# A change to a kernel

A Trainium2 kernel in Tile for eight cores. Each change is traced through the code before it is run; then its result is given, and at the end why.

## The inputs

From the reference program:

~~~python
kernel_name = 'mk_adaln_d1_jaxref_r8_9622e4'
~~~

The reference program's inputs, by name, type and shape, before any split over the cores:

~~~text
L0_attn_input: bfloat16 [8, 512, 128]
L0_attn_qkv: bfloat16 [128, 3, 16, 64]
L0_attn_q_bias: bfloat16 [16, 64]
L0_attn_positional: bfloat16 [32, 16, 64]
L0_attn_out_kernel: bfloat16 [1024, 128]
L0_attn_out_bias: bfloat16 [128]
L0_ffn_Wg: bfloat16 [128, 16]
L0_ffn_bg: bfloat16 [16]
L0_ffn_W1: bfloat16 [16, 128, 512]
L0_ffn_b1: bfloat16 [16, 512]
L0_ffn_W2: bfloat16 [16, 512, 128]
L0_ffn_b2: bfloat16 [16, 128]
L0_c: bfloat16 [8, 128]
L0_wmod: bfloat16 [128, 768]
~~~

## The kernel

This version passes the check below.

~~~python
import contextlib
import numpy as np
import ml_dtypes
import concourse.bass as bass
import concourse.tile as tile
from concourse import mybir
from concourse.kernels.custom_comms.operand import DstId, remote_transfer
from concourse.libnrt import PhysicalAddress, get_dma_mask_from_physical, logical_to_physical_core_id
BF = mybir.dt.bfloat16
F16 = mybir.dt.float16
F32 = mybir.dt.float32
I32 = mybir.dt.int32
ALU = mybir.AluOpType
AF = mybir.ActivationFunctionType
AX = mybir.AxisListType
S, D, NH, HS, NF = 512, 128, 16, 64, 32
NE, HID, CAP = 16, 512, 256
NT = 4
SLOT = 32
NOV = 15
NSLOT = 1024
QS = float((3.0 * D * HS * NH) ** -0.25)
OS = float((NH * HS * D) ** -0.25)
KAPPA = float(np.sqrt(2.0) * NF ** -0.5 * HS ** -0.5)
MAGIC = 12582912.0
OFF = [0, 512, 896, 1152]
UNITS = [[0], [1], [2, 3]]
def input_shard_spec():
    b = ("core_a", "core_b", "hbm")
    return {"L0_attn_input": (b, None, None), "L0_c": (b, None)}
def _tables():
    pos = np.arange(S, dtype=np.float64)[:, None]
    idx = np.arange(NF)[None, :]
    ang = pos * 1250 ** (-(idx // 2 * 2) / NF)
    sn, cs = np.sin(ang).T, np.cos(ang).T
    even = (np.arange(NF) % 2 == 0)[:, None]
    key = np.where(even, sn, cs)
    t1 = np.where(even, -cs, cs) * (KAPPA * QS)
    t2 = sn * (KAPPA * QS)
    one = np.ones((64, S))
    ta = np.concatenate([one, t1, t2])
    tb = np.concatenate([t1, t2, one])
    swap = np.zeros((128, 32))
    swap[np.arange(32), np.arange(32) ^ 1] = 1
    small = np.concatenate([np.eye(128), swap, np.triu(np.ones((128, 128)), 1)], axis=1)
    bf = ml_dtypes.bfloat16
    return small.astype(bf), np.concatenate([ta, tb], axis=1).astype(bf), np.concatenate([key, key]).astype(bf)
def kernel(tc, ins, outs):
    nc = tc.nc
    V, A, G, T, SY = nc.vector, nc.scalar, nc.gpsimd, nc.tensor, nc.sync
    out = outs[0]
    pid = G.partition_id()
    tabs = _tables()
    smalld = nc.inline_tensor(tabs[0], name="tsmall")
    rotd = nc.inline_tensor(tabs[1], name="trot")
    keyd = nc.inline_tensor(tabs[2], name="tkey")
    with (
        tc.tile_pool(name="sb", bufs=1) as sb,
        tc.tile_pool(name="wk", bufs=2) as wk,
        contextlib.ExitStack() as stack,
    ):
        ps = stack.enter_context(tc.tile_pool(name="ps", bufs=1, space=bass.MemoryType.PSUM))
        def pS():
            return ps.tile([128, 2, 512], F32, name="pS", tag="S", bufs=2)
        def pSb():
            return ps.tile([128, 512], BF, name="pSb", tag="S", bufs=2)
        def pO(shape=(128, 512), dt=F32):
            return ps.tile(list(shape), dt, name="pO", tag="O", bufs=1)
        def pT(dt=F32, n=512):
            return ps.tile([128, n], dt, name="pT", tag="T", bufs=3)
        def tl(shape, dt, name):
            return sb.tile(shape, dt, name=name)
        warm = tl([128, 512], BF, "warm")
        V.memset(warm[:], 1.0)
        ones = warm[:, 0:128]
        scr = tl([128, 1], F32, "scr")
        A.activation(scr[:], warm[:, 0:1], AF.Exp)
        x = tl([128, NT, D], BF, "x")
        SY.dma_start(out=x[:], in_=ins["L0_attn_input"][0].rearrange("(t p) d -> p t d", p=128))
        cT = tl([128, 1], BF, "cT")
        A.dma_start(out=cT[:], in_=ins["L0_c"][:, :].rearrange("o d -> d o"))
        tab = tl([128, 288], BF, "tab")
        SY.dma_start(out=tab[:], in_=smalld[:, :])
        wmod = tl([128, 768], BF, "wmod")
        A.dma_start(out=wmod[:], in_=ins["L0_wmod"][:, :])
        qkv = tl([128, 3, 1024], BF, "qkv")
        def ldqkv(i):
            SY.dma_start(out=qkv[:, i, :], in_=ins["L0_attn_qkv"][:, i].rearrange("d n h -> d (n h)"))
        ldqkv(0)
        posn = tl([32, 1024], BF, "posn")
        A.dma_start(out=posn[:], in_=ins["L0_attn_positional"][:, :, :].rearrange("f n h -> f (n h)"))
        qbr = tl([8, 128], BF, "qbr")
        A.dma_start(out=qbr[:], in_=ins["L0_attn_q_bias"][:, :].rearrange("(g a) h -> g (a h)", a=2))
        ldqkv(1)
        rot = tl([128, 2, 512], BF, "rot")
        SY.dma_start(out=rot[:].rearrange("p a b -> p (a b)"), in_=rotd[:, :])
        NK = 3
        KA = [tl([128, 512], BF, f"KA{s}") for s in range(NK)]
        KB = [tl([128, 512], BF, f"KB{s}") for s in range(NK)]
        for s in range(NK):
            SY.dma_start(out=KA[s][64:128, :], in_=keyd[:, :])
            SY.dma_start(out=KB[s][0:64, :], in_=keyd[:, :])
            if s == 0:
                ldqkv(2)
        xr = tl([128, NT, D], BF, "xr")
        ob = tl([128, D], BF, "ob")
        wo = tl([128, 8, D], BF, "wo")
        wg = tl([128, NE], BF, "wg")
        bg = tl([1, NE], BF, "bg")
        b1 = tl([128, HID], BF, "b1")
        G.memset(b1[:], 0.0)
        b2 = tl([NE, D], BF, "b2")
        w1 = tl([128, NE, 512], BF, "w1")
        w2 = tl([128, NE, 4, D], BF, "w2")
        def ldlate(g):
            if g == 0:
                SY.dma_start(out=ob[:], in_=ins["L0_attn_out_bias"][:].unsqueeze(0).to_broadcast([128, D]))
                SY.dma_start(out=wo[:], in_=ins["L0_attn_out_kernel"][:, :].rearrange("(g p) d -> p g d", p=128))
            elif g == 1:
                SY.dma_start(out=xr[:], in_=ins["L0_attn_input"][0].rearrange("(p t) d -> p t d", t=NT))
                SY.dma_start(out=wg[:], in_=ins["L0_ffn_Wg"][:, :])
                SY.dma_start(out=bg[:], in_=ins["L0_ffn_bg"][:].unsqueeze(0))
            elif g == 2:
                for k in range(4):
                    SY.dma_start(out=b1[32 * k:32 * k + NE, :], in_=ins["L0_ffn_b1"][:, :])
                SY.dma_start(out=b2[:], in_=ins["L0_ffn_b2"][:, :])
        def ldw(i):
            e0 = (i % 4) * 4
            if i < 4:
                SY.dma_start(out=w1[:, e0:e0 + 4, :], in_=ins["L0_ffn_W1"][e0:e0 + 4].rearrange("e d h -> d e h"))
            else:
                SY.dma_start(out=w2[:, e0:e0 + 4].rearrange("p e a b -> p e (a b)"), in_=ins["L0_ffn_W2"][e0:e0 + 4].rearrange("e (p c) d -> p e (c d)", c=4))
        ident = tab[:, 0:128]
        swap = tab[:, 128:160]
        triS = tab[:, 160:288]
        V1 = tl([128, NT, NH, 65], BF, "V1")
        G.memset(V1[:, :, :, 64:65], 1.0)
        onesf = tl([128, 16], F32, "onesf")
        G.memset(onesf[:], 1.0)
        half = tl([128, NT], F32, "half")
        G.memset(half[:], -0.5)
        fb = tl([1, 1], F32, "fb")
        G.memset(fb[:], 255.5)
        ioi = tl([128, NSLOT], I32, "ioi")
        G.iota(ioi[:], pattern=[[1, NSLOT]], base=0, channel_multiplier=0)
        pidi = tl([128, 8], I32, "pidi")
        G.iota(pidi[:], pattern=[[128, 8]], base=0, channel_multiplier=1)
        def moments(src, nm, mid=None, rs=None, fill=None):
            st = wk.tile([128, NT, 6], F32, name="st" + nm, tag="lnst")
            mv = wk.tile([128, NT, 2], F32, name="mv" + nm, tag="lnmv")
            if rs is None:
                rs = tl([128, NT], F32, "rs" + nm)
            ve = wk.tile([128, NT], F32, name="ve" + nm, tag="lnve")
            def stat(t):
                V.bn_stats(st[:, t, :], src(t))
            def aggr(t):
                V.bn_aggr(mv[:, t, :], st[:, t, :])
            def power(h):
                c = slice(2 * h, 2 * h + 2)
                V.tensor_scalar(ve[:, c], mv[:, c, 1], 1e-5, None, op0=ALU.add)
                G.tensor_tensor(rs[:, c], ve[:, c], half[:, c], op=ALU.pow)
            stat(0)
            stat(1)
            if mid is not None:
                mid()
            stat(2)
            aggr(0)
            aggr(1)
            stat(3)
            power(0)
            if fill is not None:
                fill()
            aggr(2)
            aggr(3)
            power(1)
            return mv, rs
        ET = mybir.EngineType
        man = tc.manual_schedule(engines={ET.PE, ET.Activation, ET.DVE, ET.Pool, ET.SP})
        man.__enter__()
        pw0 = pS()
        for _ in range(7):
            T.matmul(pw0[:, 0, :], lhsT=ones, rhs=warm[:], start=True, stop=True)
        th = tl([128, 1], F32, "th")
        A.activation(th[:], cT[:], AF.Tanh, scale=0.5)
        xh = tl([128, NT, D], BF, "xh")
        pidmi = tl([128, 1], I32, "pidmi")
        sl = tl([128, 1], F32, "sl")
        sil = tl([128, 1], BF, "sil")
        def silu():
            V.tensor_scalar(sl[:], th[:], 1.0, 0.5, op0=ALU.add, op1=ALU.mult)
            V.tensor_tensor(sil[:], sl[:], cT[:], op=ALU.mult)
        mva, rsa = moments(lambda t: x[:, t, :], "a", fill=silu)
        pm = pT()
        for k in range(6):
            T.matmul(pm[:, k:k + 1], lhsT=wmod[:, k * 128:(k + 1) * 128], rhs=sil[:], start=True, stop=True)
        modc = tl([128, 6], F32, "modc")
        ca1 = tl([128, 2], F32, "ca1")
        def xhat(t):
            V.tensor_scalar(xh[:, t, :], x[:, t, :], mva[:, t, 0:1], rsa[:, t:t + 1], op0=ALU.subtract, op1=ALU.mult)
        V.tensor_scalar(pidmi[:], pidi[:, 0:1], 31, None, op0=ALU.bitwise_and)
        xhat(0)
        xhat(1)
        V.tensor_copy(modc[:], pm[:, 0:6])
        xhat(2)
        xhat(3)
        V.tensor_scalar(ca1[:, 0:1], modc[:, 1:2], 1.0, None, op0=ALU.add)
        V.tensor_scalar(ca1[:, 1:2], modc[:, 4:5], 1.0, None, op0=ALU.add)
        WQ = [tl([128, 8, 128], BF, f"WQ{ab}") for ab in range(2)]
        wqv = qkv[:, 0, :].rearrange("p (g a c) -> p g a c", a=2, c=64)
        G.tensor_copy(WQ[0][:, :, 0:64], wqv[:, :, 0, :])
        G.tensor_copy(WQ[1][:, :, 64:128], wqv[:, :, 1, :])
        iof = tl([128, NSLOT], F16, "iof")
        io16 = tl([128, 16], F32, "io16")
        rev16 = tl([128, 16], F32, "rev16")
        e32 = tl([128, 16], F32, "e32")
        e32m = tl([128, 16], F32, "e32m")
        pidf = tl([128, 8], F32, "pidf")
        E = tl([128, NSLOT], BF, "E")
        lmask = tl([128, 16], F32, "lmask")
        identh = tl([128, 128], F16, "identh")
        ctx = tl([128, 16], F32, "ctx")
        sbc = tl([128, 1], BF, "sbc")
        cvec = tl([128, 16], F32, "cvec")
        pidm = tl([128, 1], F32, "pidm")
        rmask = tl([128, 8], F32, "rmask")
        G.tensor_copy(iof[:, 0:512], ioi[:, 0:512])
        G.tensor_copy(iof[:, 512:1024], ioi[:, 512:1024])
        G.tensor_copy(io16[:], ioi[:, 0:16])
        G.tensor_scalar(rev16[:], io16[:], -1.0, 16.0, op0=ALU.mult, op1=ALU.add)
        G.tensor_scalar(e32[:], io16[:], 32.0, -1.0, op0=ALU.mult, op1=ALU.add)
        G.tensor_scalar(e32m[:], io16[:], 32.0, -480.0, op0=ALU.mult, op1=ALU.add)
        G.tensor_copy(pidf[:], pidi[:])
        G.tensor_copy(pidm[:], pidmi[:])
        G.tensor_scalar(E[:, 0:512].rearrange("p (a b) -> p a b", b=SLOT), io16[:].unsqueeze(2).to_broadcast([128, 16, SLOT]), pidm[:, 0:1], None, op0=ALU.is_equal)
        G.memset(lmask[:, 0:8], 1.0)
        G.memset(lmask[:, 8:16], 0.0)
        G.tensor_copy(rmask[:], lmask[:, bass.ds(8 - pid, 8)])
        G.memset(ctx[:, 0:1], 0.0)
        ptq = pO((128, 1024), BF)
        wqT = tl([128, 8, 128], BF, "wqT")
        for g in range(8):
            T.transpose(ptq[:, g * 128:(g + 1) * 128], qkv[:, 0, g * 128:(g + 1) * 128], ident)
        A.copy(wqT[:, 0:4, :].rearrange("p a b -> p (a b)"), ptq[:, 0:512])
        ptp = pT(BF, 512)
        for g in range(8):
            T.transpose(ptp[:, g * 64:g * 64 + 32], posn[:, g * 128:(g + 1) * 128], ident[0:32, 0:32])
            T.transpose(ptp[:, g * 64 + 32:g * 64 + 64], posn[:, g * 128:(g + 1) * 128], swap[0:32, :])
        posT = tl([128, 8, 64], BF, "posT")
        A.copy(posT[:].rearrange("p a b -> p (a b)"), ptp[:])
        ptr = pT(BF, 512)
        for t in range(NT):
            T.transpose(ptr[:, t * 128:(t + 1) * 128], xh[:, t, :], ident)
        V.tensor_copy(wqT[:, 4:8, :].rearrange("p a b -> p (a b)"), ptq[:, 512:1024])
        hT = tl([128, S], BF, "hT")
        V.tensor_scalar(hT[:], ptr[:], ca1[:, 0:1], modc[:, 0:1], op0=ALU.mult, op1=ALU.add)
        pw = [pS(), pS()]
        for ab in range(2):
            r = slice(ab * 64, ab * 64 + 64)
            for g in range(8):
                T.matmul(pw[ab][:, 0, g * 64:(g + 1) * 64], lhsT=wqT[r, g, :], rhs=posT[r, g, :], start=True, stop=True)
        pqb = pT(BF, 512)
        T.transpose(pqb[:, 0:8], qbr[:], ident[0:8, 0:8])
        qbc = tl([128, 8], BF, "qbc")
        V.tensor_copy(qbc[:], pqb[:, 0:8])
        A.copy(WQ[0][:, :, 64:128], pw[0][:, 0, :].rearrange("p (g c) -> p g c", g=8))
        V.tensor_copy(WQ[1][:, :, 0:64], pw[1][:, 0, :].rearrange("p (g c) -> p g c", g=8))
        bc = tl([128, 2, 8], F32, "bc")
        def qbias():
            V.tensor_scalar(bc[0:64, 0, :], qbc[0:64, :], 1.0 / QS, None, op0=ALU.mult)
            V.tensor_scalar(bc[64:128, 1, :], qbc[64:128, :], 1.0 / QS, None, op0=ALU.mult)
            pcb = pO()
            for g in range(8):
                T.matmul(pcb[64:128, g:g + 1], lhsT=posT[0:64, g, :], rhs=qbc[0:64, g:g + 1], start=True, stop=True)
                T.matmul(pcb[0:64, 8 + g:9 + g], lhsT=posT[64:128, g, :], rhs=qbc[64:128, g:g + 1], start=True, stop=True)
            V.tensor_scalar(bc[64:128, 0, :], pcb[64:128, 0:8], 1.0 / QS, None, op0=ALU.mult)
            V.tensor_scalar(bc[0:64, 1, :], pcb[0:64, 8:16], 1.0 / QS, None, op0=ALU.mult)
        KSC = QS * QS / 8.0
        def proj_v(t, hf, eng):
            pv_ = pT()
            T.matmul(pv_[:], lhsT=hT[:, t * 128:(t + 1) * 128], rhs=qkv[:, 2, hf * 512:(hf + 1) * 512], start=True, stop=True)
            eng(V1[:, t, hf * 8:(hf + 1) * 8, 0:64], pv_[:].rearrange("p (n h) -> p n h", h=64))
        def proj_q1(g, ab):
            pq = pT()
            T.matmul(pq[:], lhsT=WQ[ab][:, g, :], rhs=hT[:], start=True, stop=True)
            q = wk.tile([128, S], BF, name=f"Q{ab}", tag=f"Q{ab}", bufs=2)
            V.scalar_tensor_tensor(q[:], pq[:], bc[:, ab, g:g + 1], rot[:, ab, :], op0=ALU.add, op1=ALU.mult)
            return q
        def proj_k(g, direct):
            s = g % NK
            pk = pT()
            T.matmul(pk[:], lhsT=qkv[:, 1, g * 128:(g + 1) * 128], rhs=hT[:], start=True, stop=True)
            if direct:
                A.mul(KA[s][0:64, :], pk[0:64, :], KSC)
                A.mul(KB[s][64:128, :], pk[64:128, :], KSC)
            else:
                k2 = wk.tile([128, S], BF, name="k2", tag="k2", bufs=2)
                A.mul(k2[:], pk[:], KSC)
                SY.dma_start(out=KA[s][0:64, :], in_=k2[0:64, :])
                SY.dma_start(out=KB[s][64:128, :], in_=k2[64:128, :])
        oT = tl([128, 8, S], BF, "oT")
        rinv = tl([128, 8, NT, 2], F32, "rinv")
        def newPT():
            return wk.tile([128, 2, 1280], BF, name="PT", tag="PT", bufs=2)
        def score_unit(g, Q, PT, u, negm=None):
            K = (KA[g % NK], KB[g % NK])
            sp = pS()
            n = 0
            for j in u:
                w = S - 128 * j
                for ab in range(2):
                    T.matmul(sp[:, ab, n:n + w], lhsT=K[ab][:, j * 128:(j + 1) * 128], rhs=Q[ab][:, j * 128:S], start=True, stop=negm is None)
                    if negm is not None:
                        T.matmul(sp[:, ab, n:n + w], lhsT=ident[0:2, ab:ab + 1].to_broadcast([2, 128]), rhs=negm[:, j * 128:S], start=False, stop=True)
                n += w
            o0 = OFF[u[0]]
            A.activation(PT[:, :, o0:o0 + n], sp[:, :, 0:n], AF.Exp)
            for j in u:
                blk = PT[:, :, OFF[j]:OFF[j] + 128]
                G.affine_select(blk, blk, pattern=[[0, 2], [1, 128]], compare_op=ALU.is_ge, fill=0.0, base=0, channel_multiplier=-1)
        def newON():
            return wk.tile([128, NT, 128], BF, name="oN", tag="oN", bufs=2)
        def pv_half(g, PT, oN, b, tag="O"):
            o = ps.tile([128, 2, 2, 65], F32, name="pv", tag=tag, bufs=2 if tag == "S" else 1)
            for ii in range(2):
                i = 2 * b + ii
                for ab in range(2):
                    for j in range(i + 1):
                        c0 = OFF[j] + (i - j) * 128
                        T.matmul(o[:, ii, ab, :], lhsT=PT[:, ab, c0:c0 + 128], rhs=V1[:, j, 2 * g + ab, :], start=(j == 0), stop=(j == i))
            norm_half(rinv[:, g, 2 * b:2 * b + 2, :], o, oN, b)
        def norm_half(ri, o, oN, b):
            V.reciprocal(ri, o[:, :, :, 64])
            dst = oN[:, 2 * b:2 * b + 2, :].rearrange("p i (a h) -> p i a h", a=2)
            V.tensor_tensor(dst, o[:, :, :, 0:64], ri.unsqueeze(3).to_broadcast([128, 2, 2, 64]), op=ALU.mult)
        def transp(g, oN, engs):
            pt = pT(BF, 512)
            n = len(engs)
            for h in range(n):
                i0, i1 = h * NT // n, (h + 1) * NT // n
                for i in range(i0, i1):
                    T.transpose(pt[:, i * 128:(i + 1) * 128], oN[:, i, :], ident)
                dst = oT[:, g, i0 * 128:i1 * 128]
                engs[h](dst, pt[:, i0 * 128:i1 * 128])
        def gates_a():
            pg = pT()
            for i, k in enumerate((2, 5)):
                T.matmul(pg[:, i * 128:(i + 1) * 128], lhsT=sil[:].to_broadcast([128, 128]), rhs=wmod[:, k * 128:(k + 1) * 128], start=True, stop=True)
            A.copy(graw[:], pg[:, 0:256])
        graw = tl([128, 256], F32, "graw")
        gsg = tl([128, 256], F32, "gsg")
        gmag = tl([128, 256], F32, "gmag")
        gab = tl([128, 2, 128], F32, "gab")
        wos = tl([128, 8, D], BF, "wos")
        gas = tl([128, D], F32, "gas")
        gob = tl([128, D], F32, "gob")
        gobh = tl([128, D], BF, "gobh")
        gb2 = tl([33, D], BF, "gb2")
        G.memset(gb2[:], 0.0)
        gsteps = [
            lambda: G.tensor_scalar(gsg[:], graw[:], 0.0, 2.0, op0=ALU.is_ge, op1=ALU.mult),
            lambda: G.tensor_scalar(gsg[:], gsg[:], -1.0, None, op0=ALU.add),
            lambda: G.tensor_tensor(gmag[:], graw[:], gsg[:], op=ALU.mult),
            lambda: G.tensor_scalar(gmag[:], gmag[:], 0.25, None, op0=ALU.max),
            lambda: G.tensor_tensor(gab[:].rearrange("p a b -> p (a b)"), gmag[:], gsg[:], op=ALU.mult),
            lambda: G.tensor_scalar(gas[:], gab[:, 0, :], QS * OS, None, op0=ALU.mult),
            lambda: G.tensor_tensor(wos[:, 0:4], wo[:, 0:4], gas[:].unsqueeze(1).to_broadcast([128, 4, D]), op=ALU.mult),
            lambda: G.tensor_tensor(wos[:, 4:8], wo[:, 4:8], gas[:].unsqueeze(1).to_broadcast([128, 4, D]), op=ALU.mult),
            lambda: G.tensor_tensor(gob[:], gab[:, 0, :], ob[:], op=ALU.mult),
            lambda: G.tensor_copy(gobh[:], gob[:]),
            lambda: (G.tensor_copy(gb2[0:1, :], gob[0:1, :]), G.tensor_tensor(gb2[32:33, :], gob[32:33, :], gobh[32:33, :], op=ALU.subtract)),
            lambda: G.tensor_copy(sbc[:], modc[:, 3:4]),
            lambda: G.tensor_copy(identh[:], ident),
            lambda: G.tensor_scalar(wgs[:], wg[:], ca1[:, 1:2], None, op0=ALU.mult),
            lambda: G.tensor_copy(wgsb[:], wgs[:]),
        ]
        wgs = tl([128, NE], F32, "wgs")
        wgsb = tl([128, NE], BF, "wgsb")
        wgc = tl([128, NE], BF, "wgc")
        def router_consts():
            pcv = pT()
            T.matmul(pcv[:, 0:16], lhsT=sbc[:].to_broadcast([128, 128]), rhs=wg[:], start=True, stop=False, skip_group_check=True)
            T.matmul(pcv[:, 0:16], lhsT=ones[0:1, :], rhs=bg[:], start=False, stop=True, skip_group_check=True)
            T.matmul(pcv[:, 16:32], lhsT=ones, rhs=wgsb[:], start=False, stop=True, skip_group_check=True)
            V.tensor_copy(cvec[:], pcv[:, 0:16])
            V.scalar_tensor_tensor(wgc[:], pcv[:, 16:32], -1.0 / D, wgs[:], op0=ALU.mult, op1=ALU.add)
        def gstep(n):
            for _ in range(n):
                if gsteps:
                    gsteps.pop(0)()
        proj_k(0, True)
        qbias()
        Qn = [proj_q1(0, 0), proj_q1(0, 1)]
        proj_k(1, False)
        PTs, oNs = {}, {}
        for g in range(7):
            Q = Qn
            Qn = [None, None]
            PTs[g] = newPT()
            score_unit(g, Q, PTs[g], UNITS[0])
            gstep(g > 1)
            if g >= 1:
                oNs[g - 1] = newON()
                pv_half(g - 1, PTs[g - 1], oNs[g - 1], 0)
            if g < 7:
                Qn[0] = proj_q1(g + 1, 0)
            if g >= 2:
                transp(g - 2, oNs[g - 2], [V.tensor_copy])
            elif g == 0:
                proj_v(0, 0, V.tensor_copy)
            score_unit(g, Q, PTs[g], UNITS[1])
            gstep(g > 1)
            if g < 7:
                Qn[1] = proj_q1(g + 1, 1)
            score_unit(g, Q, PTs[g], UNITS[2])
            if g >= 1:
                pv_half(g - 1, PTs[g - 1], oNs[g - 1], 1)
            if g == 0:
                proj_v(1, 0, A.copy)
            if g < 6:
                proj_k(g + 2, False)
            if g == 0:
                proj_v(2, 0, V.tensor_copy)
                proj_v(3, 0, A.copy)
            if 1 <= g < 5:
                proj_v(g - 1, 1, A.copy if g % 2 == 0 else V.tensor_copy)
            if g == 1:
                gates_a()
            if g == 6:
                router_consts()
            gstep(g > 0)
            if g:
                ldw(g - 1)
            ldlate(g)
        def residual(hs=(0, 1)):
            for h in hs:
                T.matmul(py[h][:, 0:256], lhsT=ident, rhs=xr[:, 2 * h:2 * h + 2, :].rearrange("p a b -> p (a b)"), start=True, stop=False, skip_group_check=True)
                T.matmul(py[h][:, 0:256].rearrange("p (a b) -> p a b", b=D), lhsT=ones[0:33, :], rhs=gb2[:].unsqueeze(1).to_broadcast([33, 2, D]), start=False, stop=False, skip_group_check=True)
        def pyt(t):
            return py[t // 2][:, (t % 2) * 128:(t % 2 + 1) * 128]
        def outproj(lhs, w, last=False):
            for t in range(NT):
                T.matmul(pyt(t), lhsT=lhs.rearrange("p (q t) -> p t q", t=NT)[:, t, :], rhs=w, start=False, stop=last, skip_group_check=True)
        def oproj(g):
            outproj(oT[:, g, :], wos[:, g, :], g == 7)
        x1 = tl([128, NT, D], F32, "x1")
        xh2 = tl([128, NT, D], BF, "xh2")
        PTs[7] = newPT()
        score_unit(7, Qn, PTs[7], UNITS[0])
        gstep(30)
        oNs[6] = newON()
        pv_half(6, PTs[6], oNs[6], 0)
        score_unit(7, Qn, PTs[7], UNITS[1])
        transp(5, oNs[5], [V.tensor_copy])
        py = [pT(), pT()]
        residual((0,))
        score_unit(7, Qn, PTs[7], UNITS[2])
        residual((1,))
        allx = [tl([128, 8, 2, D], BF, f"allx{k}") for k in range(2)]
        for k in range(2):
            A.mul(allx[k][:].rearrange("p (a r) t d -> p a (r t d)", a=4), warm[:].unsqueeze(1).to_broadcast([128, 4, 512]), 0.0)
        pv_half(6, PTs[6], oNs[6], 1)
        ldw(6)
        ldw(7)
        oNs[7] = newON()
        pv_half(7, PTs[7], oNs[7], 0, "S")
        oproj(0)
        transp(6, oNs[6], [V.tensor_copy])
        oproj(1)
        pv_half(7, PTs[7], oNs[7], 1, "S")
        def transp7(h):
            pt = pSb()
            for i in range(2 * h, 2 * h + 2):
                T.transpose(pt[:, i * 128:(i + 1) * 128], oNs[7][:, i, :], ident)
            V.tensor_copy(oT[:, 7, h * 256:(h + 1) * 256], pt[:, h * 256:(h + 1) * 256])
        for g in range(2, 6):
            oproj(g)
        transp7(0)
        transp7(1)
        oproj(6)
        rv = rinv[:].rearrange("p a b c -> p (a b c)")
        ok1 = tl([128, 64], F32, "ok1")
        G.tensor_scalar(ok1[:], rv, 1e-30, None, op0=ALU.is_ge)
        ok2 = tl([128, 64], F32, "ok2")
        G.tensor_scalar(ok2[:], rv, 1e25, None, op0=ALU.is_le)
        ok = tl([128, 64], BF, "ok")
        G.tensor_tensor(ok[:], ok1[:], ok2[:], op=ALU.mult)
        pf = pO()
        T.matmul(pf[0:1, 0:64], lhsT=ones[:, 0:1], rhs=ok[:], start=True, stop=True)
        bad64 = tl([1, 64], F32, "bad64")
        bad = tl([1, 1], I32, "bad")
        badf = tl([1, 1], F32, "badf")
        A.activation(bad64[:], pf[0:1, 0:64], AF.Relu, scale=-2.0, bias=fb[:], accum_out=badf[:])
        A.copy(bad[:], badf[:])
        oproj(7)
        xb = tl([128, NT, D], BF, "xb")
        nmr = tl([128, NT], F32, "nmr")
        ngm = tl([128, NT], F32, "ngm")
        rs2 = tl([128, NT], F32, "rs2")
        h2T = tl([128, S], BF, "h2T")
        lgs = tl([128, NT * 16], F32, "lgs")
        def ln2():
            def cpx(h):
                A.copy(xb[:, 2 * h:2 * h + 2, :].rearrange("p a b -> p (a b)"), py[h][:, 0:256])
            cpx(1)
            mv, rs = moments(pyt, "b", lambda: cpx(0), rs2)
            ptr2 = pSb()
            for t in (2, 3, 0, 1):
                T.transpose(ptr2[:, t * 128:(t + 1) * 128], xb[:, t, :], ident)
            A.copy(h2T[:], ptr2[:])
            pl = pO()
            for t in range(NT):
                T.matmul(pl[:, t * 16:(t + 1) * 16], lhsT=h2T[:, t * 128:(t + 1) * 128], rhs=wgc[:], start=True, stop=True)
            A.copy(lgs[:], pl[:, 0:64])
            V.tensor_scalar(ngm[:], mv[:, :, 0], -1.0, None, op0=ALU.mult)
        ln2()
        man.__exit__(None, None, None)
        flag = nc.values_load(bad[0:1, 0:1], min_val=0, max_val=20000)
        with tc.If(flag > 0):
            negmask = tl([128, 128], BF, "negmask")
            G.memset(negmask[:], 0.0)
            G.affine_select(negmask[:], negmask[:], pattern=[[-1, 128]], compare_op=ALU.is_ge, fill=-1e30, base=0, channel_multiplier=1)
            residual()
            bcs = tl([128, 2], F32, "bcs")
            oTs = tl([128, S], BF, "oTs")
            mx8 = tl([128, NT, 2], BF, "mx8")
            negm = tl([2, S], BF, "negm")
            with tc.For_i(0, 8, 1) as g:
                K = (KA[0], KB[0])
                pk = pT()
                T.matmul(pk[:], lhsT=qkv[:, 1, bass.ds(g * 128, 128)], rhs=hT[:], start=True, stop=True)
                A.mul(KA[0][0:64, :], pk[0:64, :], KSC)
                V.tensor_scalar(KB[0][64:128, :], pk[64:128, :], KSC, None, op0=ALU.mult)
                V.tensor_copy(bcs[:], bc[:, :, bass.ds(g, 1)].rearrange("p a b -> p (a b)"))
                Q = []
                for ab in range(2):
                    pq = pT()
                    T.matmul(pq[:], lhsT=WQ[ab][:, bass.ds(g, 1), :].rearrange("p a b -> p (a b)"), rhs=hT[:], start=True, stop=True)
                    q = wk.tile([128, S], BF, name=f"Q{ab}", tag=f"Q{ab}", bufs=2)
                    V.scalar_tensor_tensor(q[:], pq[:], bcs[:, ab:ab + 1], rot[:, ab, :], op0=ALU.add, op1=ALU.mult)
                    Q.append(q)
                for i in range(NT):
                    sp = pS()
                    n = (i + 1) * 128
                    for ab in range(2):
                        T.matmul(sp[:, ab, 0:n], lhsT=Q[ab][:, i * 128:n], rhs=K[ab][:, 0:n], start=True, stop=False)
                        T.matmul(sp[:, ab, i * 128:n], lhsT=ident, rhs=negmask[:], start=False, stop=True)
                    V.tensor_reduce(mx8[:, i, :], sp[:, :, 0:n], axis=AX.X, op=ALU.max)
                pn = pO((128, 512), BF)
                for i in range(NT):
                    T.transpose(pn[0:2, i * 128:(i + 1) * 128], mx8[:, i, :], ident)
                V.tensor_scalar(negm[:], pn[0:2, :], -1.0, None, op0=ALU.mult)
                PT = newPT()
                for u in UNITS:
                    score_unit(0, Q, PT, u, negm)
                oN = newON()
                for b in range(2):
                    o = pO((128, 2, 2, 65))
                    for ii in range(2):
                        i = 2 * b + ii
                        for ab in range(2):
                            for j in range(i + 1):
                                c0 = OFF[j] + (i - j) * 128
                                T.matmul(o[:, ii, ab, :], lhsT=PT[:, ab, c0:c0 + 128], rhs=V1[:, j, bass.ds(g * 2 + ab, 1), :].rearrange("p a b -> p (a b)"), start=(j == 0), stop=(j == i))
                    norm_half(rinv[:, 0, 2 * b:2 * b + 2, :], o, oN, b)
                pt = pT(BF, 512)
                for i in range(NT):
                    T.transpose(pt[:, i * 128:(i + 1) * 128], oN[:, i, :], ident)
                V.tensor_copy(oTs[:], pt[:])
                outproj(oTs[:], wos[:, bass.ds(g, 1), :].rearrange("p a b -> p (a b)"))
            ln2()
        man = tc.manual_schedule(engines={ET.PE, ET.Activation, ET.DVE, ET.Pool, ET.SP})
        man.__enter__()
        pwr = pS()
        for _ in range(5):
            T.matmul(pwr[:, 0, :], lhsT=ones, rhs=warm[:], start=True, stop=True)
        L = tl([128, NT, 16], F32, "L")
        G.tensor_tensor(nmr[:], ngm[:], rs2[:], op=ALU.mult)
        V.tensor_tensor(L[:], lgs[:].rearrange("p (a b) -> p a b", b=16), rs2[:].unsqueeze(2).to_broadcast([128, NT, 16]), op=ALU.mult)
        V.tensor_tensor(L[:], L[:], cvec[:].unsqueeze(1).to_broadcast([128, NT, 16]), op=ALU.add)
        for t in range(NT):
            A.activation(xh2[:, t, :], pyt(t), AF.Identity, bias=nmr[:, t:t + 1], scale=rs2[:, t:t + 1])
        mx = tl([128, NT], F32, "mx")
        V.tensor_reduce(mx[:], L[:], axis=AX.X, op=ALU.max)
        tie = tl([128, NT, 16], F32, "tie")
        Dl = tl([128, NT, 16], F32, "Dl")
        V.tensor_tensor(Dl[:], L[:], mx[:].unsqueeze(2).to_broadcast([128, NT, 16]), op=ALU.subtract)
        V.scalar_tensor_tensor(tie[:], Dl[:], 0.0, rev16[:].unsqueeze(1).to_broadcast([128, NT, 16]), op0=ALU.is_ge, op1=ALU.mult)
        mt = tl([128, NT], F32, "mt")
        V.tensor_reduce(mt[:], tie[:], axis=AX.X, op=ALU.max)
        oh = tl([128, NT, 16], BF, "oh")
        V.tensor_tensor(oh[:], tie[:], mt[:].unsqueeze(2).to_broadcast([128, NT, 16]), op=ALU.is_equal)
        Ex = tl([128, NT, 16], F32, "Ex")
        A.activation(Ex[:], Dl[:], AF.Exp)
        gs = tl([128, NT], F32, "gs")
        V.tensor_reduce(gs[:], Ex[:], axis=AX.X, op=ALU.add)
        gt = tl([128, NT], F32, "gt")
        V.reciprocal(gt[:], gs[:])
        for h in range(2):
            A.copy(x1[:, 2 * h:2 * h + 2, :].rearrange("p a b -> p (a b)"), py[h][:, 0:256])
        pr = pO()
        pn_ = pS()[:, 0, :]
        for j in range(NT):
            T.matmul(pn_[:, 0:16], lhsT=ones, rhs=oh[:, j, :], start=(j == 0), stop=(j == NT - 1))
        for j in range(NT):
            T.matmul(pr[:, 0:64].rearrange("p (a b) -> p a b", b=16), lhsT=triS, rhs=oh[:, j, :].unsqueeze(1).to_broadcast([128, NT, 16]), start=(j == 0), stop=False, skip_group_check=True)
        for j in range(NT):
            T.matmul(pr[:, j * 16:64].rearrange("p (a b) -> p a b", b=16), lhsT=ident, rhs=oh[:, j, :].unsqueeze(1).to_broadcast([128, NT - j, 16]), start=False, stop=(j == NT - 1), skip_group_check=True)
        pwr = pS()
        for _ in range(4):
            T.matmul(pwr[:, 0, :], lhsT=ones, rhs=warm[:], start=True, stop=True)
        n1 = tl([128, 16], I32, "n1")
        V.tensor_scalar(n1[:], pn_[:, 0:16], 1.0, -1.0, op0=ALU.max, op1=ALU.add)
        te = tl([128, 16], I32, "te")
        V.tensor_scalar(te[:], n1[:], 5, None, op0=ALU.arith_shift_right)
        V.tensor_tensor_scan(ctx[:, 1:16], onesf[:, 0:15], te[:, 0:15], 0.0, op0=ALU.mult, op1=ALU.add)
        cnt = tl([128, 16], F32, "cnt")
        A.copy(cnt[:], pn_[:, 0:16])
        rk = tl([128, NT, 16], F32, "rk")
        prv = pr[:, 0:64].rearrange("p (a b) -> p a b", b=16)
        A.copy(rk[:], prv)
        d2 = tl([128, NT, 16], F32, "d2")
        V.tensor_tensor(d2[:], prv, e32[:].unsqueeze(1).to_broadcast([128, NT, 16]), op=ALU.add)
        ba = tl([128, 16], F32, "ba")
        V.scalar_tensor_tensor(ba[:], ctx[:], float(SLOT), e32m[:], op0=ALU.mult, op1=ALU.subtract)
        cmp = tl([128, 16, 15], F32, "cmp")
        V.tensor_tensor(cmp[:], ctx[:, 1:16].unsqueeze(1).to_broadcast([128, 16, 15]), io16[:].unsqueeze(2).to_broadcast([128, 16, 15]), op=ALU.is_le)
        d1 = tl([128, NT, 16], F32, "d1")
        V.scalar_tensor_tensor(d1[:], prv, 32.5, ba[:].unsqueeze(1).to_broadcast([128, NT, 16]), op0=ALU.is_gt, op1=ALU.mult)
        tef = tl([128, 16], I32, "tef")
        with nc.allow_low_precision(reason="integer counts"):
            V.tensor_reduce(tef[:], cmp[:], axis=AX.X, op=ALU.add)
        V.tensor_tensor(d1[:], d1[:], d2[:], op=ALU.add)
        V.tensor_tensor(d1[:], d1[:], oh[:], op=ALU.mult)
        dest = tl([128, NT], F32, "dest")
        V.tensor_reduce(dest[:], d1[:], axis=AX.X, op=ALU.add)
        wov1 = tl([128, NOV, 512], BF, "wov1")
        wov2 = tl([128, NOV, 4, D], BF, "wov2")
        def dyn(eng, u0, u1):
            regs = [eng.alloc_register(f"te{i}") for i in range(u0, u1)]
            eng.load(regs, tef[0:1, u0:u1])
            return [eng.snap(r, min_val=0, max_val=NE - 1) for r in regs]
        def cp1(fn, v, u):
            fn(wov1[:, u, :], w1[:, bass.ds(v, 1), :].rearrange("p a b -> p (a b)"))
        def cp2(fn, v, u):
            fn(wov2[:, u].rearrange("p a b -> p (a b)"), w2[:, bass.ds(v, 1)].rearrange("p e a b -> p (e a b)"))
        every = tl([128, 8, 16], F32, "every")
        sps = list(range(0, 8))
        evs = dyn(SY, 0, 15)
        for u in sps:
            SY.dma_start(out=wov1[:, u, :], in_=ins["L0_ffn_W1"][bass.ds(evs[u], 1)].rearrange("e d h -> d (e h)"))
        for u in range(8):
            SY.dma_start(out=wov2[:, u].rearrange("p a b -> p (a b)"), in_=ins["L0_ffn_W2"][bass.ds(evs[u], 1)].rearrange("e (p c) d -> p (e c d)", c=4))
        eva = dyn(A, 8, 12)
        cp1(A.copy, eva[0], 8)
        desth = tl([128, NT], F16, "desth")
        G.tensor_copy(desth[:], dest[:])
        sel = tl([128, 2, NT, 512], BF, "sel")
        for hf in range(2):
            for t in range(NT):
                V.tensor_scalar(sel[:, hf, t, :], iof[:, hf * 512:(hf + 1) * 512], dest[:, t:t + 1], None, op0=ALU.is_equal)
            if hf == 1:
                V.tensor_scalar(E[:, 512:1024].rearrange("p (a b) -> p a b", b=SLOT), tef[:].unsqueeze(2).to_broadcast([128, 16, SLOT]), pidm[:, 0:1], None, op0=ALU.is_equal)
        evg = dyn(G, 11, 15)
        tcc = tc.collective(replica_groups=[list(range(8))], shared_outs=[every[:]], sems=1)
        cc = tcc.__enter__()
        cc.remote_dma_broadcast_einops(every[:], cnt[:], remote_sem=cc.sems[0], repeat="R p f -> S p R f")
        for u in range(11, 15):
            cp1(G.tensor_copy, evg[u - 11], u)
        xs = tl([128, NSLOT], BF, "xs")
        hh = tl([128, 4, NSLOT], BF, "hh")
        y = tl([128, 8, D], BF, "y")
        gbb = gab[:, 1, :].unsqueeze(1).to_broadcast([128, 4, D])
        def ebc(hf, n0, n1):
            return E[0:16, hf * 512 + n0 * SLOT:hf * 512 + n1 * SLOT]
        def hcs(ap, hc):
            return ap.rearrange("p (q c) -> p c q", c=4)[:, hc, :]
        def b1mm(dst, hf):
            for hc in range(4):
                r = slice(32 * hc, 32 * hc + 32)
                T.matmul(dst[hc], lhsT=hcs(b1[r, :], hc), rhs=E[r, hf * 512:(hf + 1) * 512], start=True, stop=False, skip_group_check=True)
        def relu(k, dst, src):
            if k:
                A.activation(dst, src, AF.Relu)
            else:
                V.tensor_scalar(dst, src, 0.0, None, op0=ALU.max)
        def sort(hf):
            px = pB(4 + hf)
            for t in range(NT):
                T.matmul(px[:], lhsT=xh2[:, t, :], rhs=sel[:, hf, t, :], start=(t == 0), stop=(t == NT - 1))
            A.activation(xs[:, hf * 512:(hf + 1) * 512], px[:], AF.Identity, bias=modc[:, 3:4], scale=ca1[:, 1:2])
        def ffn2(hf, ks):
            n = 4 // len(ks)
            p = [pB(k) for k in ks]
            for s in range(4):
                s_ = s % n
                T.matmul(p[s // n][:, s_ * 128:(s_ + 1) * 128], lhsT=ebc(hf, 4 * s, 4 * s + 4), rhs=b2[:], start=(s_ == 0), stop=False, skip_group_check=True)
            for hc in range(4):
                for s in range(4):
                    s_ = s % n
                    for c in range(4):
                        u = 4 * s + c
                        if hf and u >= NOV:
                            continue
                        w = (wov2 if hf else w2)[:, u, hc, :]
                        c0 = hf * 512 + u * SLOT
                        T.matmul(p[s // n][c * 32:(c + 1) * 32, s_ * 128:(s_ + 1) * 128], lhsT=hh[:, hc, c0:c0 + SLOT], rhs=w, start=False, stop=(hc == 3), skip_group_check=True, tile_position=(0, c * 32))
            for k in range(len(ks)):
                V.tensor_tensor(y[:, hf * 4 + k * n:hf * 4 + k * n + n, :], p[k][:, 0:n * 128].rearrange("p (a b) -> p a b", b=128), gbb[:, 0:n], op=ALU.mult)
        P2 = tl([128, 8, S], BF, "P2")
        db = tl([128, S], F16, "db")
        def p2(s):
            V.tensor_scalar(P2[:, s, :], db[:], pidf[:, s:s + 1], None, op0=ALU.is_equal)
        stack.close()
        pt8 = stack.enter_context(tc.tile_pool(name="pt8", bufs=1, space=bass.MemoryType.PSUM))
        def pB(k):
            return pt8.tile([128, 512], F32, name=f"pB{k}", tag=f"b{k}", bufs=1)
        bank = [pB(k)[:] for k in range(4)]
        b1mm(bank, 0)
        pdb = pB(6)
        for t in range(NT):
            T.matmul(pdb[:, t * 128:(t + 1) * 128], lhsT=desth[:, t:t + 1].to_broadcast([128, 128]), rhs=identh[:], start=True, stop=True)
        A.copy(db[:], pdb[:])
        sort(0)
        sort(1)
        cp1(A.copy, eva[1], 9)
        cp1(A.copy, eva[2], 10)
        for s in range(4):
            p2(s)
        for hc in range(4):
            for u in range(16):
                T.matmul(bank[hc][:, u * SLOT:(u + 1) * SLOT], lhsT=hcs(w1[:, u, :], hc), rhs=xs[:, u * SLOT:(u + 1) * SLOT], start=False, stop=True, skip_group_check=True)
            relu(hc % 2, hh[:, hc, 0:512], bank[hc])
        bankd = [pB(k)[:] for k in range(4, 8)]
        b1mm(bankd, 1)
        evv = dyn(V, 8, 15)
        for u in range(8, 12):
            cp2(V.tensor_copy, evv[u - 8], u)
        for u in range(12, 15):
            cp2(G.tensor_copy, evg[u - 11], u)
        cc.wait_inc(cc.sems[0], 16, acquire=[every[:]])
        tcc.__exit__(None, None, None)
        ffn2(0, [1])
        for hc in range(4):
            for u in range(NOV):
                T.matmul(bankd[hc][:, u * SLOT:(u + 1) * SLOT], lhsT=hcs(wov1[:, u, :], hc), rhs=xs[:, 512 + u * SLOT:512 + (u + 1) * SLOT], start=False, stop=True, skip_group_check=True)
            relu(hc % 2, hh[:, hc, 512:512 + NOV * SLOT], bankd[hc][:, 0:NOV * SLOT])
        pz = [pB(2), pB(3)]
        def unsort(hf, i):
            for s in range(4 * hf, 4 * hf + 4):
                T.matmul(pz[i // 2][:, (i % 2) * 128:(i % 2 + 1) * 128], lhsT=P2[:, s, i * 128:(i + 1) * 128], rhs=y[:, s, :], start=(i % 2 == 0 and s == 0), stop=(s == 7), skip_group_check=True)
        em = tl([128, 8, 16], F32, "em")
        base = tl([128, 16], F32, "base")
        gp = tl([128, NT, 16], F32, "gp")
        gpos = tl([128, NT], F32, "gpos")
        gk = tl([128, NT], F32, "gk")
        V.tensor_tensor(em[:], every[:], rmask[:].unsqueeze(2).to_broadcast([128, 8, 16]), op=ALU.mult)
        p2(4)
        V.tensor_reduce(base[:], em[:].rearrange("p r e -> p e r"), axis=AX.X, op=ALU.add)
        p2(5)
        V.tensor_tensor(gp[:], rk[:], base[:].unsqueeze(1).to_broadcast([128, NT, 16]), op=ALU.add)
        p2(6)
        V.tensor_tensor(gp[:], gp[:], oh[:], op=ALU.mult)
        p2(7)
        V.tensor_reduce(gpos[:], gp[:], axis=AX.X, op=ALU.add)
        V.scalar_tensor_tensor(gk[:], gpos[:], float(CAP), gt[:], op0=ALU.is_le, op1=ALU.mult)
        unsort(0, 0)
        unsort(0, 1)
        ffn2(1, [0, 1])
        unsort(0, 2)
        unsort(0, 3)
        fin = [tl([128, 2, D], BF, f"fin{k}") for k in range(2)]
        for k in range(2):
            unsort(1, 2 * k)
            unsort(1, 2 * k + 1)
            for i in range(2 * k, 2 * k + 2):
                V.scalar_tensor_tensor(fin[k][:, i % 2, :], pz[k][:, (i % 2) * 128:(i % 2 + 1) * 128], gk[:, i:i + 1], x1[:, i, :], op0=ALU.mult, op1=ALU.add)
        man.__exit__(None, None, None)
        with tc.collective(replica_groups=[list(range(8))], shared_outs=[allx[0][:], allx[1][:]], sems=2) as cc:
            for arm in tc.SwitchCoreId([ET.Pool], n=512):
                me, lg = int(arm) % 128, arm.logical
                rank = lg % 8
                phys = [logical_to_physical_core_id(lg - rank + r, arm.node_id_4, trn_type="TRN2") for r in range(8)]
                root = PhysicalAddress.from_phys(phys[0], node_id=arm.node_id_4)
                for k in range(2):
                    cc.remote_dma_fused([
                        remote_transfer(
                            dst_ids=[DstId(rid=root.rid, pnc=root.pnc)],
                            dma_engine_mask=get_dma_mask_from_physical(me, phys[0]),
                            remote_sem=cc.sems[k].sem,
                            src=fin[k][:].rearrange("p t d -> p (t d)"),
                            dst=allx[k][:, rank].rearrange("p t d -> p (t d)"),
                        )
                    ])
                if rank == 0:
                    total = sum(bin(get_dma_mask_from_physical(p, phys[0])).count("1") for p in phys)
                    for k in range(2):
                        cc.wait_inc(cc.sems[k], total, acquire=[allx[k][:]])
            for k in range(2):
                SY.dma_start(out=out[:, :, :].rearrange("b (p k t) d -> k p b t d", k=2, t=2)[k], in_=allx[k][:])
~~~

## The check

Each version is built for the chip and then run in the instruction-level simulator with its race detector on. The run must end, and the outputs must be finite and agree with the reference within bounds. A version can fail by a data race, a semaphore race, a deadlock, NaN or inf, wrong values, a read of memory that it has not written, or a refusal by the build. The simulator fills memory that was never written with NaN and refuses most reads of bytes that still belong to an earlier tile. Tile gives a tile its slot at its first write; tiles of one tag take their slots in the order in which the code first writes them, while other ready work may be reordered; a deadlock over slots is found when the kernel is built. The race detector takes semaphore waits and drains, with what follows from them, as order. Queue order serves between TensorE's matmuls and transposes, except in the row-tile case below; on another engine it does not order a compute instruction's write after an earlier compute instruction's read, whatever the distance. It also counts as data races, when nothing orders them, two engines on one PSUM bank and 32-partition quadrant, reads included; two matmuls from different row tiles of one tiling mode into one bank and quadrant; and two Pool instructions in which different Q7 cores both read or both write the same 16 partitions, the cores being counted from each operand's start partition. A wait on an engine's compute instruction covers its earlier compute instructions. Most reads of SBUF or PSUM bytes last written under another tensor's name are refused, padding included.

## Change 1, to the kernel above

~~~diff
--- before.py
+++ after.py
@@ -223,19 +223,6 @@
         cvec = tl([128, 16], F32, "cvec")
         pidm = tl([128, 1], F32, "pidm")
         rmask = tl([128, 8], F32, "rmask")
-        G.tensor_copy(iof[:, 0:512], ioi[:, 0:512])
-        G.tensor_copy(iof[:, 512:1024], ioi[:, 512:1024])
-        G.tensor_copy(io16[:], ioi[:, 0:16])
-        G.tensor_scalar(rev16[:], io16[:], -1.0, 16.0, op0=ALU.mult, op1=ALU.add)
-        G.tensor_scalar(e32[:], io16[:], 32.0, -1.0, op0=ALU.mult, op1=ALU.add)
-        G.tensor_scalar(e32m[:], io16[:], 32.0, -480.0, op0=ALU.mult, op1=ALU.add)
-        G.tensor_copy(pidf[:], pidi[:])
-        G.tensor_copy(pidm[:], pidmi[:])
-        G.tensor_scalar(E[:, 0:512].rearrange("p (a b) -> p a b", b=SLOT), io16[:].unsqueeze(2).to_broadcast([128, 16, SLOT]), pidm[:, 0:1], None, op0=ALU.is_equal)
-        G.memset(lmask[:, 0:8], 1.0)
-        G.memset(lmask[:, 8:16], 0.0)
-        G.tensor_copy(rmask[:], lmask[:, bass.ds(8 - pid, 8)])
-        G.memset(ctx[:, 0:1], 0.0)
         ptq = pO((128, 1024), BF)
         wqT = tl([128, 8, 128], BF, "wqT")
         for g in range(8):
@@ -262,12 +249,14 @@
         T.transpose(pqb[:, 0:8], qbr[:], ident[0:8, 0:8])
         qbc = tl([128, 8], BF, "qbc")
         V.tensor_copy(qbc[:], pqb[:, 0:8])
-        A.copy(WQ[0][:, :, 64:128], pw[0][:, 0, :].rearrange("p (g c) -> p g c", g=8))
-        V.tensor_copy(WQ[1][:, :, 0:64], pw[1][:, 0, :].rearrange("p (g c) -> p g c", g=8))
+        def wq_evac(fn, ab, g0):
+            fn(WQ[ab][:, g0:g0 + 4, 64 - 64 * ab:128 - 64 * ab], pw[ab][:, 0, g0 * 64:(g0 + 4) * 64].rearrange("p (g c) -> p g c", g=4))
+        wq_evac(A.copy, 0, 0)
+        wq_evac(V.tensor_copy, 1, 0)
         bc = tl([128, 2, 8], F32, "bc")
         def qbias():
-            V.tensor_scalar(bc[0:64, 0, :], qbc[0:64, :], 1.0 / QS, None, op0=ALU.mult)
-            V.tensor_scalar(bc[64:128, 1, :], qbc[64:128, :], 1.0 / QS, None, op0=ALU.mult)
+            G.tensor_scalar(bc[0:64, 0, :], qbc[0:64, :], 1.0 / QS, None, op0=ALU.mult)
+            G.tensor_scalar(bc[64:128, 1, :], qbc[64:128, :], 1.0 / QS, None, op0=ALU.mult)
             pcb = pO()
             for g in range(8):
                 T.matmul(pcb[64:128, g:g + 1], lhsT=posT[0:64, g, :], rhs=qbc[0:64, g:g + 1], start=True, stop=True)
@@ -372,6 +361,7 @@
             lambda: G.tensor_copy(identh[:], ident),
             lambda: G.tensor_scalar(wgs[:], wg[:], ca1[:, 1:2], None, op0=ALU.mult),
             lambda: G.tensor_copy(wgsb[:], wgs[:]),
+            lambda: G.tensor_scalar(E[:, 0:512].rearrange("p (a b) -> p a b", b=SLOT), io16[:].unsqueeze(2).to_broadcast([128, 16, SLOT]), pidm[:, 0:1], None, op0=ALU.is_equal),
         ]
         wgs = tl([128, NE], F32, "wgs")
         wgsb = tl([128, NE], BF, "wgsb")
@@ -388,8 +378,22 @@
                 if gsteps:
                     gsteps.pop(0)()
         proj_k(0, True)
+        wq_evac(A.copy, 0, 4)
         qbias()
+        G.tensor_copy(iof[:, 0:512], ioi[:, 0:512])
+        G.tensor_copy(iof[:, 512:1024], ioi[:, 512:1024])
+        G.tensor_copy(io16[:], ioi[:, 0:16])
+        G.tensor_scalar(rev16[:], io16[:], -1.0, 16.0, op0=ALU.mult, op1=ALU.add)
+        G.tensor_scalar(e32[:], io16[:], 32.0, -1.0, op0=ALU.mult, op1=ALU.add)
+        G.tensor_scalar(e32m[:], io16[:], 32.0, -480.0, op0=ALU.mult, op1=ALU.add)
+        G.tensor_copy(pidf[:], pidi[:])
+        G.tensor_copy(pidm[:], pidmi[:])
+        G.memset(lmask[:, 0:8], 1.0)
+        G.memset(lmask[:, 8:16], 0.0)
+        G.tensor_copy(rmask[:], lmask[:, bass.ds(8 - pid, 8)])
+        G.memset(ctx[:, 0:1], 0.0)
         Qn = [proj_q1(0, 0), proj_q1(0, 1)]
+        wq_evac(V.tensor_copy, 1, 4)
         proj_k(1, False)
         PTs, oNs = {}, {}
         for g in range(7):
~~~

### Trace

1. The diff, in order.
   - Hunk 1 removes thirteen Pool instructions (`iof`, `io16`, `rev16`, `e32`, `e32m`, `pidf`, `pidm`, `E[:, 0:512]`, `lmask`, `rmask`, `ctx[:, 0:1]`) from before `ptq`.
   - Hunk 2 replaces the two whole evacuations of `pw[0]` and `pw[1]` (tag S) by `wq_evac`, four groups at a time. It runs the first halves there, and moves two `bc` writes from VectorE to Pool.
   - Hunk 3 appends the `E[:, 0:512]` write to `gsteps`.
   - Hunk 4 places the second ScalarE half after `proj_k(0, True)`, twelve of the Pool instructions after `qbias()`, and the second VectorE half after the two `proj_q1` calls.

2. Indices of `wq_evac`. For ab=0 the target columns are `64 - 0 : 128 - 0`, so 64:128. For ab=1 they are `64 - 64 : 128 - 64`, so 0:64. Both match the removed lines. With g0=0 the source is columns 0:256, viewed as 4 x 64; with g0=4 it is 256:512. Both views are [128, 4, 64] on each side. The two calls per ab cover all eight groups, and `G.tensor_copy(WQ[0][:, :, 0:64], ...)` and its partner fill the other half.

3. Does any projection read a group before its second half lands? `proj_q1(0, 0)` and `proj_q1(0, 1)` read group 0, which the first halves wrote. The loop reads g+1: group 1 at g=0, 3 at g=2, 4 first at g=3, 7 at g=6. Both second halves stand in the code before the loop, so the group 4 read is traced as a read after those writes. The recovery branch reads all groups much later.

4. Slots of tag S. `pw0` takes one slot, and the two `pw` tiles follow with two bufs. The next first write under S is `sp` in `score_unit(0, ...)`. It needs `pw[0]` free, which now waits for `wq_evac(A.copy, 0, 4)`; the later `sp` needs `wq_evac(V.tensor_copy, 1, 4)`. On ScalarE the former follows only `A.mul` of `KA[0]` and `KB[0]`, which need `pk`. On VectorE the latter follows the `qbias` and `proj_q1` reads, whose matmuls precede the scores on TensorE. Neither half needs a score, so no cycle forms.

5. Tags T and O. `pm`, `ptp`, `ptr`, `pqb`, `pk` and `pq` rotate over three bufs, and each is evacuated by an instruction that precedes the reuse. `pcb` takes O after `ptq`, whose two readers, `A.copy(wqT...)` and `V.tensor_copy(wqT...)`, come before. No new tile exists.

6. PSUM collisions. Each `pS` tile is 4 KiB per partition, thus two banks, and `[:, 0, :]` is the first. ScalarE alone reads the bank of `pw[0]`, VectorE alone that of `pw[1]`. No matmul writes these banks until the slots pass on, and that waits for the reads. In `qbias` the bank of `pcb` is read only by VectorE.

7. Is Pool allowed the moved `bc` writes? `qbc` and `bc` are SBUF tiles; the PSUM tile `pcb` is still read by VectorE. An immediate multiply with bf16 input and fp32 output is of the same form as its other `tensor_scalar` work. `qbc` is written by `V.tensor_copy(qbc[:], pqb[:, 0:8])`, a traced cross-engine dependency. The VectorE writes cover `bc[64:128, 0]` and `bc[0:64, 1]`; Pool covers `bc[0:64, 0]` and `bc[64:128, 1]`. The bytes are disjoint, and the union is the whole tile before `proj_q1` reads it.

8. Do the Pool neighbours break the Q7 rule? `bc[64:128, 1, :]` starts at partition 64, so counted from there core 0 handles 64:80, while the following `G.tensor_copy(iof[:, 0:512], ...)` has core 4 there. The earlier `WQ` copies likewise use core 4. The bytes differ: `qbc` and `bc` on one side, `ioi`, `iof`, `qkv` and `WQ` on the other. The Trainium skill, on the GPSIMD engine, places the hazard where a Pool instruction reads partitions which another core wrote in the preceding one, and asks for a wait on the producer. Here neither the `bc` writes nor these Pool neighbours consume bytes that another core produced.

9. Step 8 leaves the stricter reading, by partitions without regard to bytes. In the base, `gb2[32:33, :]` starts at 32, giving core 0 partition 32. It is the eleventh gstep, reached at g=5 after `UNITS[0]`, and the next Pool instruction is an `affine_select` over 128 partitions, with core 2 at 32:48. That `affine_select` waits on a ScalarE exponential whose inputs do not come from `gb2`. So the strict reading would flag this pair as well if nothing else ordered it, in a version that passes. Either only shared bytes count or waits cover such pairs. Some risk remains.

10. Moved Pool constants. `pidmi` comes from VectorE early; `ioi`, `pidi` and `pid` precede everything. First readers: `iof` in `sel`, `rev16` in `tie`, `e32`/`e32m` in the router, `pidf` in `p2`, `rmask` in `em`, `ctx[:, 0:1]` in `ba`; all are after the loop. Within the block, `rev16` follows `io16`, and `rmask` follows both `lmask` memsets.

11. `gsteps` had 15 entries and now has 16. Pops: one at g=1, then three each for g=2..6, total 16. Before `router_consts()` at g=6 the count is 1+12+2 = 15, so `wgsb` (the fifteenth) is done. The last pop at g=6 writes `E[:, 0:512]`. `io16` and `pidm` were written before the loop, and `b1mm(bank, 0)` reads E much later.

12. Does the later Pool batch delay anything into a cycle? It stands before the first `affine_select`, needs only finished inputs, and nothing it waits for depends on the attention loop.

13. Forecast. Indices, slot order, first writes and gstep counts all close. The riskiest new access is `G.tensor_scalar(bc[64:128, 1, :], qbc[64:128, :], ...)` beside full-width Pool work; the comparable `gb2[32:33, :]` access favours a pass. A data race through the Q7 partition rule is the main alternative.

Verdict before the run: it passes the check (chance of passing: 66 in 100).

### Result

The version passed the check.

## Why change 1 passed

A near version read memory that it had not written, or went out of bounds:

~~~text
concourse.bass_interp.WorkerFailure: Worker process crashed during simulation: 1 (exit code 1), 2 (exit code 1), 3 (exit code 1), 4 (exit code 1), 5 (exit code 1), 6 (exit code 1), 7 (exit code 1), 8 (exit code 1)
Worker 1 raised RuntimeError: Attempt to read data for sbuf tensor wgsb_306 (id: 81) accessed memory that's uninitialized
(The other workers' errors are in this exception's `raised`, and on stderr.)
~~~

From that version to this one:

~~~diff
--- before.py
+++ after.py
@@ -360,7 +360,7 @@
             lambda: G.tensor_copy(sbc[:], modc[:, 3:4]),
             lambda: G.tensor_copy(identh[:], ident),
-            lambda: G.tensor_scalar(E[:, 0:512].rearrange("p (a b) -> p a b", b=SLOT), io16[:].unsqueeze(2).to_broadcast([128, 16, SLOT]), pidm[:, 0:1], None, op0=ALU.is_equal),
             lambda: G.tensor_scalar(wgs[:], wg[:], ca1[:, 1:2], None, op0=ALU.mult),
             lambda: G.tensor_copy(wgsb[:], wgs[:]),
+            lambda: G.tensor_scalar(E[:, 0:512].rearrange("p (a b) -> p a b", b=SLOT), io16[:].unsqueeze(2).to_broadcast([128, 16, SLOT]), pidm[:, 0:1], None, op0=ALU.is_equal),
         ]
         wgs = tl([128, NE], F32, "wgs")
~~~

The place that could most easily have broken is the order of the entries in `gsteps`. The list held fifteen entries, and the change appends a sixteenth, the write of `E[:, 0:512]`. The loop pops one entry at g=1, since `gstep(g > 1)` is then zero, and three per trip for g=2 to 5, so thirteen are gone before g=6. Two more go there before `router_consts()`, which makes fifteen. The last of those is `G.tensor_copy(wgsb[:], wgs[:])`, and `router_consts()` then reads `rhs=wgsb[:]`. The `gstep(g > 0)` that follows it pops entry sixteen.

In the near version the `E` entry stood fourteenth, which made `wgs` fifteenth and `wgsb` sixteenth. The matmul on `wgsb` was then written before its only writer, so no dependency could point at a producer. The message names `wgsb_306` as uninitialized. The rule comes from the code and the message: the code order of first write and read decides. What that read would return on a chip was not tried.

In this version the sixteenth entry is harmless. `E[:, 0:512]` is first read in `b1mm(bank, 0)`, long after the loop, and its inputs `io16` and `pidm` are written before the loop.

The trace in hindsight. The forecast was right. Step 11 decided it: it counts 1+12+2 = 15 pops before `router_consts()`, so `wgsb` is written, and places `E` at the last pop of g=6. The recount agrees.

Step 4 is false in one phrase, "follows only `A.mul` of `KA[0]` and `KB[0]`": `A.copy(wqT[:, 0:4, :]...)` and `A.copy(posT[:]...)`, among others, also precede that half on ScalarE. None needs a score, so its finding of no cycle stands.

The pass shows that the risk named in step 9 did not come true here: the half-range Pool writes beside full-width Pool work were not reported. It does not show which of step 9's two reasons holds, that they share no bytes or that waits order them.

To carry over. When an entry is added to a list of deferred instructions that a loop pops at fixed points, count the pops before each reader in code order and check that the entry which writes its operand is among them.
